# A change to a kernel

A Trainium2 kernel in raw Bass. Each change is traced through the code before it is run; then its result is given, and at the end why.

## The inputs

From the reference program:

~~~python
kernel_name = 'mk_conv_preact_d2_conv_nchw512_r4_cc65c7'
~~~

The reference program's inputs, by name, type and shape:

~~~text
x: float32 [32, 128, 16, 16]
L0_conv_grid1: float32 [128, 12]
L0_conv_base_w1: float32 [16, 128]
L0_conv_spline_w1: float32 [16, 128, 8]
L0_conv_scaler1: float32 [16, 128]
L0_conv_grid2: float32 [16, 12]
L0_conv_base_w2: float32 [128, 16]
L0_conv_spline_w2: float32 [128, 16, 8]
L0_conv_scaler2: float32 [128, 16]
L1_conv_w_pw1: float32 [256, 128]
L1_conv_w_pw2: float32 [128, 256]
L1_conv_star_scale: float32 [1]
L1_conv_star_bias: float32 [1]
L1_conv_rw_fc1_w: float32 [64, 128, 1, 1]
L1_conv_rw_fc1_b: float32 [64]
L1_conv_rw_conv_w: float32 [64, 64, 1, 1]
L1_conv_rw_conv_b: float32 [64]
L1_conv_rw_fc2_w: float32 [1024, 64, 1, 1]
L1_conv_rw_fc2_b: float32 [1024]
L1_conv_sp_fc1_w: float32 [64, 128, 3, 3]
L1_conv_sp_fc1_b: float32 [64]
L1_conv_sp_fc2_w: float32 [1024, 64, 3, 3]
L1_conv_sp_fc2_b: float32 [1024]
L1_conv_complex_weights: float32 [16, 9, 4, 2]
L1_conv_spatial_weights: float32 [16, 16, 4]
~~~

## The kernel

This version passes the check below. Parts that the changes do not touch are left out, as marked.

~~~python
from contextlib import ExitStack
import numpy as np
import concourse.bass as bass
from concourse import mybir
F32 = mybir.dt.float32
F16 = mybir.dt.float16
BF16 = mybir.dt.bfloat16
I32 = mybir.dt.int32
ALU = mybir.AluOpType
ACT = mybir.ActivationFunctionType
AX = mybir.AxisListType.X
P = 128
NB = 32
C = 128
SIDE = 16
HW = SIDE * SIDE
MED = 2 * C
NF = 4
HID = 64
TAPS = 9
KH = 16
KNOTS = 12
ORDER = 3
NK = KNOTS - 1 - ORDER
GROUP = 4
EPS = 1e-5
FMAX = 3.4028235e38
IT = 4
NIT = NB // IT
PAIRS = 5
GROUPS = 6
LEFT_PART = [0, 0, 0, 1, 1, 2]
RIGHT_PART = [0, 1, 2, 0, 1, 0]
BLOCK = 32
LOOP = 7
X_CHUNKS = 8
HALF = NB // 2
NPAIR = HALF // 2
def pair_tap(p):
    return min(2 * p, TAPS - 2)
def slots():
    inner = range(1, SIDE // 2)
    half = SIDE // 2
    found = [((0, 0), (0, half)), ((half, 0), (half, half))]
    for first in (0, 1):
        for ky in range(first, SIDE, 2):
            found += [((ky, kx), (ky, kx)) for kx in inner]
        for ky in range(first, half, 2):
            if ky:
                found += [((ky, kx), (ky, kx)) for kx in (0, half)]
    assert len(found) == P
    return found
def constants():
    half = SIDE // 2
    fs = half + 1
    ident = np.eye(P)
    group = np.kron(np.eye(P // GROUP), np.full((GROUP, GROUP), 1.0 / GROUP))
    h, w = np.divmod(np.arange(HW), SIDE)
    forward = np.zeros((P, 2, 2, 64))
    inverse = np.zeros((2, 64, 2, P))
    sym = np.zeros((SIDE, fs, 2, 2, P))
    for n, (fa, fb) in enumerate(slots()):
        odd, col = divmod(n, 64)
        real = fa != fb
        for part, (ky, kx) in enumerate((fa, fb)):
            angle = 2 * np.pi * (ky * h + kx * w) / SIDE
            wave = np.cos(angle) if real or part == 0 else -np.sin(angle)
            forward[:, odd, part, col] = wave[:P] / SIDE
            inverse[part, col, odd] = wave[:P] * (1 if real else 2) / SIDE
            re_im = 0 if real else part
            if real or kx not in (0, half):
                sym[ky, kx, re_im, part, n] = 1
            else:
                sym[ky, kx, re_im, part, n] = 0.5
                sym[(SIDE - ky) % SIDE, kx, re_im, part, n] = 0.5 if re_im == 0 else -0.5
    sym = sym.reshape(2, SIDE * fs // 2, 2, 2 * P).transpose(1, 0, 2, 3).reshape(SIDE * fs // 2, -1)
    return {
        "ident": ident, "group": group, "apart": ident - group, "forward": forward.reshape(P, -1),
        "inverse": inverse.reshape(P, -1), "sym": sym,
    }
class Steps:
    def __init__(self, eng, sem):
        self.eng, self.sem, self.base, self.n = eng, sem, 0, 0
    def did(self, ins):
        ins.then_inc(self.sem, 1)
        self.n += 1
    def settle(self):
        self.eng.wait_ge(self.sem, self.base + self.n)
    def then(self, ins):
        self.did(ins)
        self.settle()
    def enter(self, start, i, per):
        self.base, self.n = start + i * per, 0
    def leave(self, start, rounds, per):
        assert self.n == per, self.n
        self.base, self.n = start + rounds * per, 0
EARLY = {"ident": P, "group": P, "apart": P, "grid1": KNOTS, "spline1": NK * KH, "base1": KH, "scaler1": KH}
KAN2 = {"grid2": KNOTS, "spline2": NK * C, "base2": C, "scaler2": C}
LATER = {"conv": TAPS * HID, "rw1": HID, "pw1": MED, "rwc": P, "pw2": MED, "logit_bias": 32, "hidden_bias": 3,
         "star": 2, "forward": 4 * 64, "inverse": 2 * P, "pixel_filters": 2 * NF}
SYM = {"sym": 4 * 2 * P, "filters": 2 * 2 * NF}
def columns(pack, name):
    lo = sum(list(pack.values())[:list(pack).index(name)])
    return slice(lo, lo + pack[name])
def build(nc, x, early, kan2, later, sym, branch_r, branch_s, out):
    ctx = ExitStack()
    with ctx:
        def sb(name, shape, dt=F32):
            return ctx.enter_context(nc.sbuf_tensor(name, shape, dt))
        def ps(name, shape, dt=F32):
            return ctx.enter_context(nc.psum_tensor(name, shape, dt))
        def sem(name):
            return ctx.enter_context(nc.semaphore(name))
# ... lines 114 to 119 left out
        def of(tensor, pack, name):
            return tensor[:, columns(pack, name)]
# ... lines 122 to 126 left out
        rwc_t = of(later_sb, LATER, "rwc")
# ... lines 128 to 172 left out
        r1 = sb("r1", [P, 512])
        s_all = sb("s_all", [P, NIT, 2, SIDE, SIDE])
        r2 = sb("r2", [P, 2, HW], BF16)
        r2_sum = sb("r2_sum", [P, NIT, 2])
# ... lines 177 to 200 left out
        bank = [ps(f"bank{n}", [P, 512])[:, :] for n in range(8)]
# ... lines 202 to 220 left out
        rw1_done, conv_done, rwc_done = sem("rw1_done"), sem("conv_done"), sem("rwc_done")
        r1_ready, s1_ready, r2_ready = sem("r1_ready"), sem("s1_ready"), sem("r2_ready")
        sums_ready, logits_done, copied, turned, soft_in, soft_exp = (sem(n) for n in (
            "sums_ready", "logits_done", "copied", "turned", "soft_in", "soft_exp"))
# ... lines 225 to 227 left out
        dft_done, xt_done, w_done, spec_ready, sw_ready = (sem(n) for n in (
            "dft_done", "xt_done", "w_done", "spec_ready", "sw_ready"))
        terms_ready, prod_ready, qt_ready, y_done, y_ready = (sem(n) for n in (
            "terms_ready", "prod_ready", "qt_ready", "y_done", "y_ready"))
        sp_done, sp_added, folded_done, folded_ready, waves_ready, fin_ready, stored = (sem(n) for n in (
            "sp_done", "sp_added", "folded_done", "folded_ready", "waves_ready", "fin_ready", "stored"))
        def one(ap, n):
            if isinstance(n, int):
                return ap[:, n]
            return ap[:, bass.ds(n, 1)].squeeze(1)
        def half_of(half):
            return slice(half * HALF, (half + 1) * HALF)
        def pixels(t):
            return t.rearrange("p k (h w) -> p k h w", w=SIDE)
        def of_part(half, part, last):
            rows = rt_cols[:, half].rearrange("p m (q g f) b -> p (m q) g (f b)", q=4, f=NF)
            first = LEFT_PART.index(part)
            return rows[:, :, first, :] if last is None else rows[:, :, first + 1:last + 1, :]
# ... lines 246 to 251 left out
            def load(n):
                sp.dma_start(x_all[:, n * k:(n + 1) * k, :],
                             x[n * k:(n + 1) * k].rearrange("b c h w -> c b (h w)")).then_inc(in_x[n], 16)
# ... lines 255 to 281 left out
            def places(half, layer):
                n = (C, KH)[layer]
                images = half_of(half)
                pool.wait_ge(inv_ready, 2)
                pool.wait_ge(dist_ready[half], layer + 1)
                for k in range(1, ORDER + 1):
                    m = KNOTS - k
                    pool.tensor_tensor(k_rel[0:n, k - 1, 0:m, images], k_dist[0:n, 0:m, images],
                                       k_inv[0:n, layer, k - 1, 0:m].unsqueeze(2).broadcast_to([n, m, HALF]), ALU.mult).then_inc(rel_ready[half], 1)
# ... lines 291 to 312 left out
            def products(i):
                pool.wait_ge(terms_ready, 3 * i + 3)
                if not isinstance(i, int) or i >= 1:
                    pool.wait_ge(y_done, i)
                halved = [t[:, :, :, :].rearrange("p m a (o s) -> p m a o s", o=2) for t in (t_re, t_im)]
                pool.tensor_tensor(prod[:, :, :, 0, :], halved[0][:, :, 0], halved[1][:, :, 1], ALU.subtract).then_inc(prod_ready, 1)
                pool.tensor_tensor(prod[:, :, :, 1, :], halved[0][:, :, 1], halved[1][:, :, 0], ALU.add).then_inc(prod_ready, 1)
            def unfold(i):
                pool.wait_ge(folded_ready, 2 * i + 2)
                if not isinstance(i, int) or i >= 1:
                    pool.wait_ge(fin_ready, i)
                pool.tensor_tensor(waves[:, 0, :], folded[:, 0, :], folded[:, 1, :], ALU.add).then_inc(waves_ready, 1)
                pool.tensor_tensor(waves[:, 1, :], folded[:, 0, :], folded[:, 1, :], ALU.subtract).then_inc(waves_ready, 1)
                pool.wait_ge(waves_ready, 2 * i + 2)
                pool.wait_ge(sp_added, i + 1)
                pool.tensor_tensor(one(x_all, i), one(x_all, i), waves[:, :, :].rearrange("p u s -> p (u s)"), ALU.add).then_inc(fin_ready, 1)
# ... lines 329 to 336 left out
        def _(act):
            act.dma_start(kan2_sb[:, :], kan2).then_inc(in_kan2, 16)
            tables = Steps(act, tables_set)
            def ahead(function):
                tables.settle()
                tables.did(act.activation(scratch[:, :], eps[:, 0:1], function))
            act.wait_ge(const_set, 1)
            ahead(ACT.Sqrt)
            def deviation(half, n):
                act.wait_ge(const_set, 1)
                act.wait_ge(var_ready[half], n)
                act.activation(small[:, 0, half_of(half)], gm_var[half], ACT.Sqrt, bias=eps[:, 0:1]).then_inc(std_ready[half], 1)
            def sigmoid_sum(half, layer):
                n, sums = ((KH, kan_hid), (C, kan_out))[layer]
                act.wait_ge(kan_done[half], layer + 1)
                act.activation(k_in[0:n, 1, half_of(half)], sums[half][0:n, :], ACT.Sigmoid).then_inc(kan_sig[half], 1)
            def sigmoid_in(half, layer):
                n = (C, KH)[layer]
                act.wait_ge(kan_in[half], layer + 1)
                act.activation(k_in[0:n, 1, half_of(half)], k_in[0:n, 0, half_of(half)], ACT.Sigmoid).then_inc(kan_sig[half], 1)
# ... lines 357 to 370 left out
            def z_high(it, images=range(IT)):
                for k in images:
                    b = it * IT + k
                    act.activation(z_all[:, b, 0, :], x_all[:, b, :], ACT.Identity,
                                   bias=coef[:, 3, b:b + 1], scale=coef[:, 2, b:b + 1]).then_inc(zh_ready[it], 1)
            def route_hidden(it):
                act.wait_ge(rw1_done, it + 1)
                if it >= 1:
                    act.wait_ge(rwc_done, it)
                act.activation(r1[:, :], bank[2 + it % 2], ACT.Relu, bias=bias_col[:, 1:2], scale=w_max[:, 1:2]).then_inc(r1_ready, 1)
            def conv_hidden(it):
                act.wait_ge(conv_done, it + 1)
                for j in range(2):
                    act.activation(s_all[:, it, j].rearrange("p h w -> p (h w)"), bank[it % 2][:, j * HW:(j + 1) * HW], ACT.Relu,
                                   bias=bias_col[:, 0:1], scale=w_max[:, 0:1], accum_out=win[:, 1, 1, it, j:j + 1]).then_inc(s1_ready, 1)
            def second_hidden(it):
                act.wait_ge(rwc_done, it + 1)
                if it >= 1:
                    act.wait_ge(r2_ready, 2 * it)
                for j in range(2):
                    act.activation(r2[:, j, :], bank[5 + it % 2][:, j * HW:(j + 1) * HW], ACT.Relu,
                                   bias=bias_col[:, 2:3], accum_out=r2_sum[:, it, j:j + 1]).then_inc(r2_ready, 1)
            act.wait_ge(coef_ready[0], 1)
            z_high(0, (0, 1))
            z_high(1)
            z_high(2)
            route_hidden(0)
            z_high(3)
            deviation(1, 1)
            conv_hidden(0)
            act.wait_ge(filt_done, 2)
            act.activation(filters[:, :], bank[4].bitcast(BF16)[:, 0:512], ACT.Identity).then_inc(filt_ready, 1)
            second_hidden(0)
            sigmoid_in(1, 0)
            route_hidden(1)
            conv_hidden(1)
            second_hidden(1)
            sigmoid_sum(1, 0)
            sigmoid_in(1, 1)
            route_hidden(2)
            conv_hidden(2)
            second_hidden(2)
            sigmoid_sum(1, 1)
            ahead(ACT.Sqrt)
# ... lines 415 to 419 left out
            conv_hidden(3)
            second_hidden(3)
            z_high(5)
            route_hidden(4)
            conv_hidden(4)
            second_hidden(4)
            def logits_copy(half):
                act.wait_ge(logits_done, half + 1)
                if half:
                    act.wait_ge(turned, 1)
                act.activation(by_image[:, :, :].rearrange("p s m -> p (s m)"), bank[7 - 7 * half], ACT.Identity).then_inc(copied, 1)
            def exponentials(half):
                act.wait_ge(soft_in, half + 1)
                act.activation(logit, logit, ACT.Exp).then_inc(soft_exp, 1)
            def repeated_part(half, part):
                act.wait_ge(rt_ready, 3 * half + part + 1)
                copies = of_part(half, part, (2, 4)[part])
                act.activation(copies, of_part(half, part, None).unsqueeze(2).broadcast_to(list(copies.shape)), ACT.Identity).then_inc(rt_dup, 1)
            def relu_square(i):
                act.wait_ge(v_done, i + 1)
                if not isinstance(i, int) or i >= 1:
                    act.wait_ge(sq_ready, i)
                act.activation(relu_v[:, :], bank[0], ACT.Relu, scale=w_max[:, 2:3]).then_inc(relu_ready, 1)
                act.wait_ge(relu_ready, i + 1)
                if not isinstance(i, int) or i >= 1:
                    act.wait_ge(xp_ready, i)
                act.activation(sq_v[:, :], relu_v[:, :], ACT.Square).then_inc(sq_ready, 1)
            def spectrum(i):
                act.wait_ge(dft_done, i + 1)
                if not isinstance(i, int) or i >= 1:
                    act.wait_ge(terms_ready, 3 * i)
                act.activation(spec[:, :, :, :].rearrange("p m a s -> p (m a s)"), bank[2], ACT.Identity).then_inc(spec_ready, 1)
            def spatial_mix(i):
                act.wait_ge(w_done, i + 1)
                if not isinstance(i, int) or i >= 1:
                    act.wait_ge(qt_ready, i)
                act.activation(swt[:, :, :], mixed_pixel, ACT.Identity).then_inc(sw_ready, 1)
            def route_copy(n):
                act.wait_ge(rt_done, n + 1)
                if not isinstance(n, int) or n >= 1:
                    act.wait_ge(w_done, 2 * n)
                act.activation(route[:, :, :], bank[7][:, 0:2 * P].rearrange("p (m c) -> p m c", m=2), ACT.Identity).then_inc(rt_out, 1)
            def y_copy(i):
                act.wait_ge(y_done, i + 1)
                if not isinstance(i, int) or i >= 1:
                    act.wait_ge(folded_done, i)
                act.activation(y_sb[:, :, :].rearrange("p a d -> p (a d)"), bank[1][:, 0:2 * C], ACT.Identity).then_inc(y_ready, 1)
            def folded_copy(i):
                act.wait_ge(folded_done, i + 1)
                if not isinstance(i, int) or i >= 1:
                    act.wait_ge(waves_ready, 2 * i)
                act.activation(folded[:, 0, :], bank[7][:, 2 * P:3 * P], ACT.Identity,
                               bias=one(coef[:, 1, :].unsqueeze(2), i)).then_inc(folded_ready, 1)
                act.activation(folded[:, 1, :], bank[7][:, 3 * P:], ACT.Identity).then_inc(folded_ready, 1)
            logits_copy(0)
            z_high(6)
            exponentials(0)
            route_hidden(5)
            conv_hidden(5)
            second_hidden(5)
            z_high(7)
            repeated_part(0, 0)
            repeated_part(0, 1)
            route_hidden(6)
            conv_hidden(6)
            second_hidden(6)
            relu_square(0)
            route_copy(0)
            route_hidden(7)
            spectrum(0)
            relu_square(1)
            conv_hidden(7)
            spatial_mix(0)
            second_hidden(7)
            def round_of(i, pair, j, between=None):
                relu_square(i + 2)
                spectrum(i + 1)
                spatial_mix(i + 1)
                if j == 0:
                    route_copy(pair + 1)
                if between:
                    between()
                y_copy(i)
                folded_copy(i)
            round_of(0, 0, 0)
            round_of(1, 0, 1)
            round_of(2, 1, 0)
            round_of(3, 1, 1, lambda: logits_copy(1))
            round_of(4, 2, 0)
            round_of(5, 2, 1)
            exponentials(1)
            round_of(6, 3, 0)
# ... lines 512 to 530 left out
        def _(dve):
# ... lines 532 to 540 left out
            def inverses(layer, n, grid):
                for k in range(1, ORDER + 1):
                    steps.did(tt(k_den[0:n, layer, k - 1, 0:KNOTS - k], grid[:, k:KNOTS], grid[:, 0:KNOTS - k], ALU.subtract))
                steps.settle()
                for k in range(1, ORDER + 1):
                    last = dve.reciprocal(k_inv[0:n, layer, k - 1, 0:KNOTS - k], k_den[0:n, layer, k - 1, 0:KNOTS - k])
                    if k < ORDER:
                        steps.did(last)
                last.then_inc(inv_ready, 1)
# ... lines 550 to 552 left out
            def statistics(start, stop):
                k = NB // X_CHUNKS
                for b in range(start, stop):
                    if b % k == 0:
                        dve.wait_ge(in_x[b // k], 16)
                    dve.bn_stats(stats[:, b, :], x_all[:, b, :]).then_inc(stats_in[b // HALF], 1)
# ... lines 559 to 573 left out
            def group_spread(half, n):
                images = half_of(half)
                dve.wait_ge(gm_out[half], n)
                steps.did(dve.tensor_scalar(t6[:, images], gm_dev[half], (0.5, 1.0)[n - 1], None, ALU.mult))
                if n == 1:
                    steps.did(dve.tensor_scalar(g_mean[:, images], gm_mean[half], 0.5, None, ALU.mult))
                else:
                    steps.did(tt(g_mean[:, images], coef[:, 1, images], gm_mean[half], ALU.subtract))
                steps.settle()
                steps.then(tt(t4[:, images], t6[:, images], t6[:, images], ALU.mult))
                tt(t5[:, images], t4[:, images], var[:, images], ALU.add).then_inc(gm_in[half], 1)
            def inverse_deviation(half, n):
                images = half_of(half)
                dve.wait_ge(std_ready[half], n)
                steps.then(dve.reciprocal(small[:, 7, images], small[:, 0, images]))
            def kan_input(half):
                images = half_of(half)
                inverse_deviation(half, 1)
                steps.then(tt(t1[:, images], t6[:, images], small[:, 7, images], ALU.mult))
                steps.did(tt(nan_mask[:, images], t1[:, images], t1[:, images], ALU.is_equal))
                steps.then(dve.tensor_scalar(t2[:, images], t1[:, images], FMAX, -FMAX, ALU.min, ALU.max))
                dve.copy_predicated(k_in[:, 0, images], nan_mask[:, images], t2[:, images]).then_inc(kan_in[half], 1)
                dve.wait_ge(kan_in[half], 1)
# ... lines 597 to 618 left out
            def kan_hidden(half):
                images = half_of(half)
                dve.wait_ge(kan_sig[half], 2)
                tt(k_in[0:KH, 0, images], kan_hid[half][0:KH, :], k_in[0:KH, 1, images], ALU.mult).then_inc(kan_in[half], 1)
                dve.wait_ge(kan_in[half], 2)
            def image_coefficients(half):
                ca, cb = (coef[:, n, half_of(half)] for n in range(2))
                images = half_of(half)
                dve.wait_ge(kan_sig[half], 4)
                steps.then(tt(t1[:, images], k_in[:, 1, images], small[:, 7, images], ALU.mult))
                steps.did(tt(t2[:, images], t6[:, images], t1[:, images], ALU.mult))
                steps.then(dve.tensor_scalar(ca, t1[:, images], 1.0, None, ALU.add))
                tt(mean[:, images], t2[:, images], mean[:, images], ALU.add).then_inc(gm_in[half], 1)
                steps.did(dve.scalar_tensor_tensor(out=cb, in0=g_mean[:, images], scalar=-1.0, in1=t1[:, images], op0=ALU.mult, op1=ALU.mult))
                steps.then(tt(t3[:, images], ca, ca, ALU.mult))
                steps.did(tt(var[:, images], t3[:, images], var[:, images], ALU.mult))
                steps.settle()
            def z_coefficients(half):
                images = half_of(half)
                ca, cb, cza, czb = (coef[:, n, images] for n in range(4))
                inverse_deviation(half, 2)
                steps.did(tt(cza, ca, small[:, 7, images], ALU.mult))
                tt(czb, g_mean[:, images], small[:, 7, images], ALU.mult).then_inc(coef_ready[half], 1)
                dve.wait_ge(coef_ready[half], 1)
                steps.settle()
# ... lines 644 to 647 left out
            for n, span in enumerate(spans):
                dve.tensor_reduce(maxima[:, n:n + 1], later_sb[:, span], AX, ALU.max, apply_absolute_value=True).then_inc(max_cols, 1)
            kan_input(0)
            kan_layer(0, 0)
            dve.wait_ge(max_rows, 1)
            steps.then(dve.tensor_reduce(maxima_t[:, 0:1], bank[0][0:3, 128:256], AX, ALU.max))
            dve.tensor_scalar(maxima_d[:, :], ident[0:3, 0:3], maxima_t[:, 0:1], None, ALU.mult).then_inc(max_diag, 1)
            kan_hidden(0)
            dve.wait_ge(max_done, 1)
# ... lines 657 to 665 left out
            def z_high(it, images):
                for k in images:
                    b = it * IT + k
                    dve.tensor_scalar(z_all[:, b, 0, :], x_all[:, b, :], coef[:, 2, b:b + 1], coef[:, 3, b:b + 1],
                                      ALU.mult, ALU.add).then_inc(zh_ready[it], 1)
            def z_low(it):
                for k in range(IT):
                    b = it * IT + k
                    steps.did(dve.tensor_scalar(z32[:, k, :], x_all[:, b, :], coef[:, 2, b:b + 1], coef[:, 3, b:b + 1], ALU.mult, ALU.add))
                steps.settle()
                dve.wait_ge(zh_ready[it], IT)
                images = slice(it * IT, (it + 1) * IT)
                tt(z_all[:, images, 1, :], z32[:, :, :], z_all[:, images, 0, :], ALU.subtract).then_inc(zl_ready, 1)
            def edges(lo, hi):
                dve.wait_ge(s1_ready, 2 * hi)
                flat = s_all[:, lo:hi].rearrange("p n j h w -> p (n j) h w")
                r, c = (t[:, lo:hi].rearrange("p n j e -> p (n j) e") for t in (rows, cols_sum))
                steps.did(dve.tensor_reduce(r, flat[:, :, 0:SIDE:SIDE - 1, :], AX, ALU.add))
                steps.did(dve.tensor_reduce(c, flat[:, :, :, 0:SIDE:SIDE - 1].rearrange("p n h e -> p n e h"), AX, ALU.add))
                steps.did(dve.tensor_copy(corners[:, lo:hi].rearrange("p n j a e -> p (n j) a e"),
                                          flat[:, :, 0:SIDE:SIDE - 1, 0:SIDE:SIDE - 1]))
            def windows(half):
                its = slice(half * NIT // 2, (half + 1) * NIT // 2)
                steps.settle()
                sums = win[:, :, :, its, :]
                bar = bars[:, :, :, its, :]
                total = sums[:, 1, 1]
                r, c = rows[:, its], cols_sum[:, its]
                for k, e in ((0, 1), (2, 0)):
                    steps.did(tt(sums[:, 1, k], total, c[:, :, :, e], ALU.subtract))
                    steps.did(tt(sums[:, k, 1], total, r[:, :, :, e], ALU.subtract))
                    for ex in range(2):
                        steps.did(tt(bar[:, e, ex], r[:, :, :, e], corners[:, its, :, e, ex], ALU.subtract))
                steps.settle()
                for k, e in ((0, 1), (2, 0)):
# ... lines 701 to 723 left out
            windows(0)
            def image_sums(half):
                dve.wait_ge(zeroed, 4)
                if half:
                    dve.wait_ge(logits_done, 1)
                dve.wait_ge(win_done, half + 1)
                steps.settle()
                its = slice(half * NIT // 2, (half + 1) * NIT // 2)
                dve.wait_ge(r2_ready, 2 * its.stop)
                win_b = win_p[:, :, :].rearrange("p q (n g j) -> p q n g j", g=2, j=2)[:, :, its]
                taps = win[:, :, :, :, :].rearrange("p a b n j -> p (a b) n j")[:, :, its]
                r2_b = r2_p[:, :].rearrange("p (n g j) -> p n g j", g=2, j=2)[:, its]
                for g in range(2):
                    rows_g = slice(HID * g, HID * g + HID)
                    for u in range(2):
                        rows_u = slice(HID * u, HID * u + HID)
                        dve.tensor_scalar(win_b[rows_u, 0:4, :, g, :], taps[rows_g, u:8:2], 1.0 / HW, None, ALU.mult).then_inc(sums_ready, 1)
                    dve.tensor_scalar(win_b[HID:P, 4, :, g, :], taps[rows_g, 8], 1.0 / HW, None, ALU.mult).then_inc(sums_ready, 1)
                    dve.tensor_scalar(r2_b[:, :, g, :], r2_sum[rows_g, its, :], 1.0 / HW, None, ALU.mult).then_inc(sums_ready, 1)
            by_filter = logit.rearrange("p (q f) b -> p q f b", f=NF)
            over = [P, 8, NF, NPAIR]
            sm = rt_max[:, 0]
            def logits(half):
                dve.wait_ge(turned, half + 1)
                tt(logit, bank[7 - 7 * half][:, 0:16 * HALF].rearrange("p (t b) -> p t b", b=NPAIR),
                   bias_t.unsqueeze(2).broadcast_to([P, 32, NPAIR]), ALU.add).then_inc(logits_read, 1)
            def centred(half):
                dve.wait_ge(logits_read, half + 1)
                steps.then(dve.tensor_reduce(sm, by_filter.rearrange("p q f b -> p q b f"), AX, ALU.max))
                tt(by_filter, by_filter, sm.unsqueeze(2).broadcast_to(over), ALU.subtract).then_inc(soft_in, 1)
            def routing(half):
                dve.wait_ge(soft_exp, half + 1)
                steps.then(dve.tensor_reduce(sm, by_filter.rearrange("p q f b -> p q b f"), AX, ALU.add))
                steps.then(dve.reciprocal(rt_max[:, 1], sm))
                steps.then(tt(by_filter, by_filter, rt_max[:, 1].unsqueeze(2).broadcast_to(over), ALU.mult))
            def routing_part(half, part):
                own = of_part(half, part, None)
                left = rt_res.rearrange("p (q f) b -> p q (f b)", f=NF)
                src = left if part else logit.rearrange("p (q f) b -> p q (f b)", f=NF)
                if part == 0:
                    dve.wait_ge(rt_zeroed, 1)
                dve.tensor_copy(own, src).then_inc(rt_ready, 1)
                if part < 2:
                    dve.wait_ge(rt_ready, 3 * half + part + 1)
                    steps.then(tt(left, src, own, ALU.subtract))
            def halves(i, p):
                dve.wait_ge(sq_ready, i + 1)
                if not isinstance(i, int) or i >= 2:
                    dve.wait_ge(xt_done, i - 1)
                dve.tensor_scalar(xp[p].rearrange("p t m -> p (t m)"), sq_v, star[:, 0:1],
                                  star[:, 1:2], ALU.mult, ALU.add).then_inc(xp_ready, 1)
                dve.wait_ge(xp_ready, i + 1)
                if not isinstance(i, int) or i >= 1:
                    dve.wait_ge(dft_done, i)
                    dve.wait_ge(eo_ready, i)
# ... lines 779 to 781 left out
            def terms(i):
                dve.wait_ge(spec_ready, i + 1)
                dve.wait_ge(w_done, i + 1)
                if not isinstance(i, int) or i >= 1:
                    dve.wait_ge(prod_ready, 2 * i)
                wide_shape = [P, 2, 2, P - 2]
                tt(t_re[:, :, :, 2:P], spec[:, :, :, 2:P], mixed_slot[:, :, 0, 2:P].unsqueeze(2).broadcast_to(wide_shape), ALU.mult).then_inc(terms_ready, 1)
                tt(t_im[:, :, :, 2:P], spec[:, :, :, 2:P], mixed_slot[:, :, 1, 2:P].unsqueeze(2).broadcast_to(wide_shape), ALU.mult).then_inc(terms_ready, 1)
                tt(t_re[:, :, :, 0:2], spec[:, :, :, 0:2], mixed_slot[:, :, :, 0:2], ALU.mult).then_inc(terms_ready, 1)
            def spatial(i):
                dve.wait_ge(sw_ready, i + 1)
                dve.wait_ge(xt_done, i + 1)
                if not isinstance(i, int) or i >= 1:
                    dve.wait_ge(sp_done, i)
                tt(qt[:, :, :], bank[5].rearrange("p (m s) -> p m s", m=2), swt[:, :, :], ALU.mult).then_inc(qt_ready, 1)
            def finish(i):
                dve.wait_ge(sp_done, i + 1)
                dve.scalar_tensor_tensor(out=one(x_all, i), in0=one(x_all, i), scalar=one(coef[:, 0, :].unsqueeze(2), i),
                                         in1=bank[6][:, 0:HW], op0=ALU.mult, op1=ALU.add).then_inc(sp_added, 1)
            image_sums(0)
            z_low(5)
# ... lines 803 to 815 left out
            def round_of(i, p):
                halves(i + 2, p)
                terms(i + 1)
                spatial(i + 1)
                finish(i)
# ... lines 821 to 862 left out
        def _(pe):
            mm = pe.matmul
            def turn(dst, src, n):
                return pe.transpose(dst, src, ident[0:n, 0:n])
            def group_means(half, n):
                pe.wait_ge(gm_in[half], 2 * n - 1)
                src = (small[:, 1, half_of(half)], mean[:, half_of(half)])[n - 1]
                for dst, w in ((gm_dev[half], apart), (gm_mean[half], group)):
                    last = mm(dst, w, src, start=True, stop=True)
                last.then_inc(gm_out[half], 1)
            def group_variances(half, n):
                pe.wait_ge(gm_in[half], 2 * n)
                mm(gm_var[half], group, small[:, 6, half_of(half)], start=True, stop=True).then_inc(var_ready[half], 1)
            def kan_sums(half, layer):
                n, w, dst, outputs = ((C, kan1_t, kan_hid[half], KH), (KH, kan2_t, kan_out[half], C))[layer]
                pe.wait_ge(kan_w_ready, 2)
                for k in range(NK + 1):
                    if k in (0, NK):
                        pe.wait_ge(kan_rhs[half], 2 * layer + 1 + k // NK)
                    for o in range(0, outputs, 32):
                        outs = slice(o, min(o + 32, outputs))
                        last = mm(dst[outs, :], w[:, k, outs], k_rhs[0:n, k, half_of(half)], start=(k == 0), stop=(k == NK))
                last.then_inc(kan_done[half], 1)
            def stir(n):
                for _ in range(n):
                    mm(bank[1][:, 0:P], group, ident, start=True, stop=True)
            pe.wait_ge(in_early, 16)
            pe.wait_ge(in_x[2], 16)
# ... lines 891 to 896 left out
            for part in range(2):
                for k in range(4):
                    u, c = divmod(k, 2)
                    last = mm(bank[5][:, part * NF:(part + 1) * NF], sym_sb[:, u, c, part * P:(part + 1) * P],
                              cw_sb[:, u, c:2 * NF:2], start=(k == 0), stop=(k == 3))
            last.then_inc(filt_done, 1)
# ... lines 903 to 907 left out
            pe.wait_ge(const_set, 3)
            mm(bank[0][:, 256:259], ones[:, :], maxima_d[:, :], start=True, stop=True).then_inc(max_done, 1)
            stir(16)
            kan_sums(0, 1)
# ... lines 912 to 920 left out
            def taps(it, n, lo=0, hi=TAPS + 1):
                u = it % 2
                w, part = passes[n]
                if n == 0 and lo == 0:
                    pe.wait_ge(zh_ready[it], IT)
                    if it >= 2:
                        pe.wait_ge(r1_ready, it - 1)
                        pe.wait_ge(s1_ready, 2 * it - 2)
                        pe.wait_ge(r2_ready, 2 * it - 2)
                if part == 1 and lo == 0:
                    pe.wait_ge(zl_ready, it + 1)
                order = [TAPS] + ([*around, centre] if n == 2 else [centre, *around])
                for t in order[lo:hi]:
                    dy, dx = (t // 3 - 1, t % 3 - 1) if t < TAPS else (0, 0)
                    rows_in, cols_in = (slice(max(d, 0), SIDE + min(d, 0)) for d in (dy, dx))
                    rows_out, cols_out = (slice(max(-d, 0), SIDE + min(-d, 0)) for d in (dy, dx))
                    for g in range(2):
                        b = it * IT + 2 * g
                        dst = pixels(bank[2 + u if t == TAPS else u][HID * g:HID * g + HID, :].rearrange("p (k s) -> p k s", k=2))
                        last = mm(dst[:, :, rows_out, cols_out], w[:, t, :], pixels(z_all[:, b:b + 2, part, :])[:, :, rows_in, cols_in],
                                  start=(n == 0 and t in (TAPS, centre)), stop=(n == 2 and t in (TAPS, centre)))
                    if n == 2 and t == TAPS:
                        last.then_inc(rw1_done, 1)
                    if n == 2 and t == centre:
                        last.then_inc(conv_done, 1)
            def second_pointwise(it):
                pe.wait_ge(r1_ready, it + 1)
                mm(bank[5 + it % 2], rwc_t, r1[:, :], start=True, stop=True).then_inc(rwc_done, 1)
            taps(0, 0)
            taps(0, 1)
            taps(0, 2, 0, 3)
            group_means(1, 1)
            taps(0, 2, 3)
            second_pointwise(0)
            pe.wait_ge(filt_cols, 2 * GROUPS)
            for n in range(4):
                last = pe.transpose(bank[4].bitcast(BF16)[:, n * P:(n + 1) * P], f_cols[:, n, :], ident_b[:, :])
            last.then_inc(filt_done, 1)
            taps(1, 0, 0, 5)
            group_variances(1, 1)
            taps(1, 0, 5)
            taps(1, 1)
            taps(1, 2)
            second_pointwise(1)
            taps(2, 0, 0, 7)
            kan_sums(1, 0)
# ... lines 967 to 983 left out
            def logits(half):
                pe.wait_ge(in_branch, 32)
                pe.wait_ge(sums_ready, 8 * (half + 1))
                for p in range(PAIRS):
                    for f in range(NF):
                        mm(bank[7 - 7 * half][NB * f:NB * f + NB, 0:MED], win_p[:, p, :], sp_t[:, p, f, :],
                           start=(p == 0), stop=(p == PAIRS - 1))
                for f in range(NF):
                    last = mm(bank[7 - 7 * half][NB * f:NB * f + NB, MED:2 * MED], r2_p[:, :], rwf_t[:, f, :], start=True, stop=True)
                last.then_inc(logits_done, 1)
            def turn_logits(half):
                pe.wait_ge(copied, half + 1)
                dst = bank[7 - 7 * half][:, 0:16 * HALF].rearrange("p (m j s f n) -> p s m j f n", j=2, s=2, f=NF, m=2)
                pick = ident.rearrange("p (f n j) -> p j f n", f=NF, j=2)[:, :, :, half * NPAIR:(half + 1) * NPAIR]
                for s in range(2):
                    for m in range(2):
                        last = mm(dst[:, s, m], by_image[:, s, m * P:(m + 1) * P], pick, start=True, stop=True)
                last.then_inc(turned, 1)
            logits(0)
            taps(5, 0)
            def expand(i):
                if not isinstance(i, int) or i >= 1:
                    pe.wait_ge(relu_ready, i)
                z = one(z_all, i)
                for t in range(2):
                    cols = slice(t * P, (t + 1) * P)
                    for n, (part, w) in enumerate(((0, pw1_h), (1, pw1_h), (0, pw1_l))):
                        last = mm(bank[0][:, t * MED:(t + 1) * MED], z[:, part, cols], w, start=(n == 0), stop=(n == 2))
                last.then_inc(v_done, 1)
            def transform(i, p):
                pe.wait_ge(eo_ready, i + 1)
                if not isinstance(i, int) or i >= 1:
                    pe.wait_ge(spec_ready, i)
                dst = bank[2].rearrange("p (m a s) -> p m a s", m=2, a=2)
                for odd in range(2):
                    for m in range(2):
                        last = mm(dst[:, m, :, 64 * odd:64 * odd + 64], eo[:, odd, m * P:(m + 1) * P], forward[:, odd, :, :],
                                  start=True, stop=True)
                last.then_inc(dft_done, 1)
                if not isinstance(i, int) or i >= 1:
                    pe.wait_ge(qt_ready, i)
                for m in range(2):
                    for t in range(2):
                        last = turn(bank[5][:, m * HW + t * P:m * HW + (t + 1) * P], xp[p][:, t, m * P:(m + 1) * P], P)
                last.then_inc(xt_done, 1)
            def mix(i, pair, j):
                pe.wait_ge(rt_out, pair + 1)
                if not isinstance(i, int) or i >= 1:
                    pe.wait_ge(terms_ready, 3 * i)
                    pe.wait_ge(sw_ready, i)
                for m in range(2):
                    for s in range(2):
                        start = BLOCK * (2 * j + s)
                        last = mm(bank[3 + s][:, m * HW:(m + 1) * HW], route[start:start + BLOCK, m, :],
                                  filters[start:start + BLOCK, (1 - s) * HW:(2 - s) * HW], start=True, stop=True)
                last.then_inc(w_done, 1)
            def turn_route(n, half):
                if isinstance(n, int) and n == 0:
                    pe.wait_ge(rt_ready, 3)
                    pe.wait_ge(rt_dup, 2)
                if not isinstance(n, int) or n >= 1:
                    pe.wait_ge(rt_out, n)
                if not isinstance(n, int) or n >= 2:
                    pe.wait_ge(folded_ready, 4 * (n - 1))
                for m in range(2):
                    last = mm(bank[7][:, m * P:(m + 1) * P], one(rt_cols[:, half, m].rearrange("p r b -> p b r"), n - half * NPAIR),
                              ident_b[:, :], start=True, stop=True)
                last.then_inc(rt_done, 1)
            def reduce(i):
                pe.wait_ge(prod_ready, 2 * i + 2)
                if not isinstance(i, int) or i >= 1:
                    pe.wait_ge(y_ready, i)
                for odd in range(2):
                    for m in range(2):
                        last = mm(bank[1][:, odd * C:(odd + 1) * C], prod[:, m, odd].rearrange("p a s -> p (a s)"), pw2_t[:, m, :],
                                  start=(m == 0), stop=(m == 1))
                last.then_inc(y_done, 1)
            def compose(i, turned_routes):
                pe.wait_ge(qt_ready, i + 1)
                if not isinstance(i, int) or i >= 1:
                    pe.wait_ge(sp_added, i)
                for m in range(2):
                    last = mm(bank[6][:, 0:HW], pw2_t[:, m, :], qt[:, m, :], start=(m == 0), stop=(m == 1))
                last.then_inc(sp_done, 1)
                pe.wait_ge(y_ready, i + 1)
                pe.wait_ge(rt_out, turned_routes)
                if not isinstance(i, int) or i >= 1:
                    pe.wait_ge(folded_ready, 2 * i)
                for odd in range(2):
                    last = mm(bank[7][:, (2 + odd) * P:(3 + odd) * P], y_sb[:, odd, :], inverse[:, odd, :], start=True, stop=True)
                last.then_inc(folded_done, 1)
            turn_logits(0)
            taps(5, 1)
            taps(5, 2)
            second_pointwise(5)
            for n in range(3):
                taps(6, n)
            second_pointwise(6)
            taps(7, 0)
            pe.wait_ge(s1_ready, 2 * (NIT - 1))
            expand(0)
            taps(7, 1)
            pe.wait_ge(logits_read, 1)
            turn_route(0, 0)
            taps(7, 2, 0, 5)
            pe.wait_ge(r1_ready, NIT - 1)
            pe.wait_ge(r2_ready, 2 * NIT - 2)
            transform(0, 0)
            expand(1)
            taps(7, 2, 5)
            second_pointwise(7)
            pe.wait_ge(filt_ready, 1)
            mix(0, 0, 0)
            def round_of(i, pair, j, half=0, between=None):
                if isinstance(i, int) and i == 0:
                    transform(1, 1)
                    expand(2)
                else:
                    if isinstance(i, int) and i == 4:
                        pe.wait_ge(copied, 2)
                    if isinstance(i, int) and i == 5:
                        pe.wait_ge(logits_read, 2)
                    expand(i + 2)
                    transform(i + 1, 1 - j)
                mix(i + 1, pair + j, 1 - j)
                if j == 0:
                    turn_route(pair + 1, half)
                if between:
                    between()
                if isinstance(i, int) and i == 0:
                    pe.wait_ge(s1_ready, 2 * NIT)
                reduce(i)
                if isinstance(i, int) and i == 0:
                    pe.wait_ge(r2_ready, 2 * NIT)
                compose(i, pair + 2)
            def logits_between():
                pe.wait_ge(relu_ready, 6)
                logits(1)
            def turn_between():
                pe.wait_ge(relu_ready, 7)
                turn_logits(1)
# ... lines 1125 to 1128 left out
            with pe.Fori(0, 4) as k:
                for n in range(4):
                    round_of(4 * k + HALF - 2 + n, 2 * k + NPAIR - 1 + n // 2, n % 2, 1)
            transform(NB - 1, 1)
            mix(NB - 1, NPAIR * 2 - 1, 1)
            reduce(NB - 2)
            compose(NB - 2, NB // 2)
            reduce(NB - 1)
            compose(NB - 1, NB // 2)
def packed(pack, rows, parts):
    assert list(parts) == list(pack)
    flat = [np.reshape(parts[name], (rows, pack[name])) for name in pack]
    return np.ascontiguousarray(np.concatenate(flat, axis=1))
def layout(inputs):
    given = {name.split("_conv_", 1)[-1]: np.asarray(a) for name, a in inputs.items()}
    con = {name: a.astype(np.float32) for name, a in constants().items()}
    twice = lambda a: np.concatenate([a, a])
    rwc = np.zeros((P, P), np.float32)
    rwc[:HID, :HID] = rwc[HID:, HID:] = given["rw_conv_w"][:, :, 0, 0].T
    early = packed(EARLY, P, {
        "ident": con["ident"], "group": con["group"], "apart": con["apart"], "grid1": given["grid1"],
        "spline1": given["spline_w1"].transpose(1, 2, 0), "base1": given["base_w1"].T, "scaler1": given["scaler1"].T,
    })
    kan2 = packed(KAN2, KH, {
        "grid2": given["grid2"], "spline2": given["spline_w2"].transpose(1, 2, 0),
        "base2": given["base_w2"].T, "scaler2": given["scaler2"].T,
    })
    later = packed(LATER, P, {
        "conv": given["sp_fc1_w"].reshape(HID, C, TAPS).transpose(1, 2, 0), "rw1": given["rw_fc1_w"][:, :, 0, 0].T,
        "pw1": given["w_pw1"].T, "rwc": rwc, "pw2": given["w_pw2"].reshape(C, 2, P).transpose(2, 1, 0),
        "logit_bias": np.concatenate([given["sp_fc2_b"], given["rw_fc2_b"]]).reshape(2, NF, 2, P)[:, :, :, None].transpose(4, 2, 3, 0, 1).repeat(2, axis=2),
        "hidden_bias": np.stack([twice(given[n]) for n in ("sp_fc1_b", "rw_fc1_b", "rw_conv_b")], axis=1),
        "star": np.broadcast_to(np.concatenate([given["star_scale"], given["star_bias"]]), (P, 2)),
        "forward": con["forward"], "inverse": con["inverse"],
        "pixel_filters": given["spatial_weights"].reshape(2, P, NF).transpose(1, 0, 2),
    })
    sym = packed(SYM, 72, {
        "sym": con["sym"], "filters": given["complex_weights"].reshape(2, 72, 2 * NF).transpose(1, 0, 2),
    })
    branch_r = given["rw_fc2_w"][:, :, 0, 0].T
    by_tap = given["sp_fc2_w"].reshape(NF * MED, HID, TAPS).transpose(2, 1, 0)
    branch_s = np.stack([by_tap[pair_tap(p):pair_tap(p) + 2].reshape(2 * HID, NF * MED) for p in range(PAIRS)], axis=1)
    return {"x": given["x"], "early": early, "kan2": kan2, "later": later, "sym": sym,
            "branch_r": np.ascontiguousarray(branch_r), "branch_s": branch_s.reshape(P, -1)}
def kernel(**inputs):
    import concourse.bacc as bacc
    from concourse.bass_utils import run_bass_kernel_spmd
    nc = bacc.Bacc("TRN2", target_bir_lowering=False, num_devices=1)
    arrays, args = {}, []
    for name, a in layout(inputs).items():
        arrays[f"in_{name}"] = a = np.ascontiguousarray(a)
        args.append(nc.dram_tensor(f"in_{name}", a.shape, mybir.dt.from_np(a.dtype), kind="ExternalInput").ap())
    args.append(nc.dram_tensor("out_0", (NB, C, SIDE, SIDE), F32, kind="ExternalOutput").ap())
    build(nc, *args)
    r = run_bass_kernel_spmd(nc, [arrays], core_ids=[0])
    return r.results[0]["out_0"]
~~~

## The check

Each version is built for the chip and then run in the instruction-level simulator with its race detector on. The run must end, and the outputs must be finite and agree with the reference within bounds. A version can fail by a data race, a semaphore race, a deadlock, NaN or inf, wrong values, a read of memory that it has not written, or a refusal by the build. The simulator fills memory that was never written with NaN and refuses most reads of bytes that still belong to an earlier tile.

## Change 1, to the kernel above

~~~diff
--- before.py
+++ after.py
@@ -388,7 +388,7 @@
                 if it >= 1:
                     act.wait_ge(r2_ready, 2 * it)
                 for j in range(2):
-                    act.activation(r2[:, j, :], bank[5 + it % 2][:, j * HW:(j + 1) * HW], ACT.Relu,
+                    act.activation(r2[:, j, :], bank[5 + j][:, 0:HW], ACT.Relu,
                                    bias=bias_col[:, 2:3], accum_out=r2_sum[:, it, j:j + 1]).then_inc(r2_ready, 1)
             act.wait_ge(coef_ready[0], 1)
             z_high(0, (0, 1))
@@ -739,7 +739,7 @@
                         rows_u = slice(HID * u, HID * u + HID)
                         dve.tensor_scalar(win_b[rows_u, 0:4, :, g, :], taps[rows_g, u:8:2], 1.0 / HW, None, ALU.mult).then_inc(sums_ready, 1)
                     dve.tensor_scalar(win_b[HID:P, 4, :, g, :], taps[rows_g, 8], 1.0 / HW, None, ALU.mult).then_inc(sums_ready, 1)
-                    dve.tensor_scalar(r2_b[:, :, g, :], r2_sum[rows_g, its, :], 1.0 / HW, None, ALU.mult).then_inc(sums_ready, 1)
+                    dve.tensor_scalar(r2_b[:, :, :, g], r2_sum[rows_g, its, :], 1.0 / HW, None, ALU.mult).then_inc(sums_ready, 1)
             by_filter = logit.rearrange("p (q f) b -> p q f b", f=NF)
             over = [P, 8, NF, NPAIR]
             sm = rt_max[:, 0]
@@ -945,7 +945,14 @@
                         last.then_inc(conv_done, 1)
             def second_pointwise(it):
                 pe.wait_ge(r1_ready, it + 1)
-                mm(bank[5 + it % 2], rwc_t, r1[:, :], start=True, stop=True).then_inc(rwc_done, 1)
+                if it >= 1:
+                    pe.wait_ge(r2_ready, 2 * it)
+                for g in range(2):
+                    rows_g = slice(HID * g, HID * g + HID)
+                    for k in range(2):
+                        last = mm(bank[5 + g][HID * k:HID * k + HID, 0:HW], rwc_t[rows_g, HID * k:HID * k + HID], r1[rows_g, k * HW:(k + 1) * HW],
+                                  start=True, stop=True)
+                last.then_inc(rwc_done, 1)
             taps(0, 0)
             taps(0, 1)
             taps(0, 2, 0, 3)
@@ -1144,7 +1151,7 @@
     con = {name: a.astype(np.float32) for name, a in constants().items()}
     twice = lambda a: np.concatenate([a, a])
     rwc = np.zeros((P, P), np.float32)
-    rwc[:HID, :HID] = rwc[HID:, HID:] = given["rw_conv_w"][:, :, 0, 0].T
+    rwc[:HID, :HID] = rwc[HID:, HID:] = rwc[:HID, HID:] = rwc[HID:, :HID] = given["rw_conv_w"][:, :, 0, 0].T
     early = packed(EARLY, P, {
         "ident": con["ident"], "group": con["group"], "apart": con["apart"], "grid1": given["grid1"],
         "spline1": given["spline_w1"].transpose(1, 2, 0), "base1": given["base_w1"].T, "scaler1": given["scaler1"].T,
~~~

### Trace

1. The diff, hunk by hunk.
 - `second_hidden` (ACT): the source changes from `bank[5 + it % 2]`, half `j`, to `bank[5 + j][:, 0:HW]`. Each `it` now reads both bank 5 and bank 6.
 - `image_sums` (DVE): the destination becomes `r2_b[:, :, :, g]`.
 - `second_pointwise` (PE): one full matmul becomes four K=64, M=64, N=256 matmuls into banks 5 and 6, with an added `r2_ready >= 2*it` wait. One `rwc_done` increment remains.
 - `layout`: all four 64x64 blocks of `rwc` now hold the weight.

2. Is the arithmetic still right? `r1` holds image 4*it+2g+k at rows 64g and columns 256k. The new product for (g,k) is `rwc_t[rows_g, 64k:64k+64].T @ r1[rows_g, k]`, placed in bank 5+g at rows 64k. Block (1,0), for example, is rows 64:128 and columns 0:64, which the `layout` hunk fills by `rwc[HID:, :HID]`. ACT with j=0 reads bank 5, so `r2_sum[64k.., it, j]` is image 2j+k. DVE then writes `r2_b[p, n, G, K=g] = r2_sum[rows_K, n, G]`. With the layout `(n g j)` that is index 4n+2G+K. Shapes are [64, its, 2] on both sides, so the mapping holds.

3. Are the operands legal? Both operands start at partition 0 or 64 on the same rows, and outputs start at 0 or 64. Row tile 0 writes only bank 5 and row tile 64 only bank 6. The Trainium skill's PSUM page forbids different row tiles in one bank at once, while different column tiles in one bank on disjoint partitions are allowed. `start=True` clears bits in the written quadrants only: k=0 takes quadrants 0-1 and k=1 takes quadrants 2-3. Nothing accumulates. This closes.

4. Does `rwc_done` cover all four matmuls? It sits on the last, and matmuls finish in program order as the skill's TensorE page states. `route_hidden(it)` waits for `rwc_done >= it` before overwriting `r1`, so that count is unchanged.

5. Can the added wait hang? For it=1 it needs `r2_ready >= 2`, from `second_hidden(0)`, which needs `rwc_done >= 1` and comes after the `filt_done >= 2` wait. PE issues both earlier. For it=7 it needs 14, from `second_hidden(6)`, which ACT issues before `relu_square(0)`; PE had already waited for 14 ahead of `transform(0, 0)`. No cycle. The wait also protects banks 5 and 6 from overwriting before the previous ACT read.

6. Bank use at it=0: bank 5 was already taken after the filter sums. Bank 6 is now written one iteration earlier. The placement of the `gm_*` and `kan_*` views is left out. Formerly the iterations alternated whole-bank writes of 5 and 6 while `group_variances(1, 1)` and `kan_sums(1, 0)` were still running, but the unseen lines do not let a full claim be made.

7. The last trip, it=7. Formerly it used bank 6 alone; now it uses bank 5 as well. PE program order near the end is: `pe.wait_ge(r2_ready, 2 * NIT - 2)`, `transform(0, 0)`, `expand(1)`, `taps(7, 2, 5)`, `second_pointwise(7)`, `mix(0, 0, 0)`. `transform(0, 0)` writes `turn(bank[5][:, m * HW + t * P:...])`, that is all 512 columns of bank 5, and increments `xt_done` to 1. Then `second_pointwise(7)` writes `bank[5][0:128, 0:256]`. Has the reader of the transposes finished by then?

8. The reader is `spatial(0)` on DVE: it waits `sw_ready >= 1` and `xt_done >= 1`, then reads all of `bank[5]`. `sw_ready` comes from `spatial_mix(0)`, which waits `w_done >= 1`, which `mix(0, 0, 0)` increments. That mix stands after `second_pointwise(7)` on PE, and matmuls complete in order. So on every schedule `spatial(0)` reads columns 0:256 (the m=0 half) after they hold pointwise results. Image 0's spatial branch would be wrong, with finite numbers.

9. Is the ACT read of that bank ordered with its neighbours? ACT order is `conv_hidden(7)`, `spatial_mix(0)`, `second_hidden(7)`. The increment of `sw_ready` that releases `spatial(0)` comes before `second_hidden(7)` is issued. ACT then reads `bank[5]` at j=0 while DVE may read the same bank. The skill's PSUM page says such a ScalarE and VectorE pair on one bank and quadrant collides, reads against reads included.

10. The next PE write of bank 5 is `transform(1, 1)`, first in `round_of(0)`. Its waits are `eo_ready >= 2`, `spec_ready >= 1` and `qt_ready >= 1`. `spec_ready` 1 comes from `spectrum(0)`, before `second_hidden(7)` on ACT. `eo_ready` 2 follows `halves(1)`, which needs `sq_ready >= 2` from `relu_square(1)`, also before it. `qt_ready` 1 comes from `spatial(0)`, released by `spatial_mix(0)`, before it again. `mix(0,0,0)` adds only `rt_out` and `filt_ready`. The wait that would cover it, `pe.wait_ge(r2_ready, 2 * NIT)`, stands after `reduce(0)`, ahead of `compose(0)`, and protects bank 6 only. So the transposes into bank 5 and ACT's read of `bank[5][:, 0:HW]` have no printed order.

11. A possible closure: if DVE ran `image_sums(1)`, which waits `r2_ready >= 16`, before `spatial(0)`, `qt_ready` would carry the order. Those DVE lines (803 to 815) are left out. PE's separate `r2_ready` wait in round 0 indicates that `qt_ready` does not imply it.

12. Weighing. The overwrite of step 8 is certain, and would show only at the final comparison. The unordered bank 5 accesses of steps 9 and 10 stand in the same rounds and would be reported by the race detector while the run is still going. The forecast is a data race on bank 5 between `second_hidden(7)` and `spatial(0)` or `transform(1, 1)`, with wrong values for image 0 as the fallback.

Verdict before the run: it fails with a data race (chance of passing: 3 in 100).

### Result

The version failed with a data race.

~~~text
PsumBankConflict: PSUM bank conflict (core 0): DVE READ(bank5) and the earlier Activation READ(bank5) both use PSUM bank 5, partitions 0-31, and nothing orders them: the earlier instruction is Activation instruction #101 and engine DVE is only synchronized with Activation instructions through #100.
Prior Instruction I-404 : ACT Activation wait:S[r2_ready]>=14 out=[dt.bfloat16@r2_set:[[512, 128], [1, 256]], dt.float32@r2_sum_set+14:[[16, 128], [1, 1]]] in=[dt.float32@bank5_set:[[512, 128], [1, 256]], dt.float32@later_sb_set+1314:[[1837, 128], [1, 1]], 1, 0] func=ActivationFunctionType.Relu  update:S[r2_ready]++1
Current Instruction I-1229 : DVE TensorTensor wait:S[xt_done]>=1 out=[dt.float32@qt_set:[[512, 128], [1, 512]]] in=[dt.float32@bank5_set:[[512, 128], [1, 512]], dt.float32@swt_set:[[512, 128], [1, 512]]] op=AluOpType.mult  update:S[qt_ready]++1
~~~

## Trying a fix

Step 9 found it: I-404, `second_hidden(7)` at `r2_ready` 14, and I-1229, `spatial(0)`, both read bank 5; steps 8 and 10 add the overwrite and the unordered later write. The repair must finish pointwise 7 and its ACT reads before the first transposes.

~~~diff
--- before.py
+++ after.py
@@ -487,9 +487,9 @@
             route_copy(0)
             route_hidden(7)
+            second_hidden(7)
             spectrum(0)
             relu_square(1)
             conv_hidden(7)
             spatial_mix(0)
-            second_hidden(7)
             def round_of(i, pair, j, between=None):
                 relu_square(i + 2)
@@ -1095,9 +1095,9 @@
             taps(7, 2, 0, 5)
             pe.wait_ge(r1_ready, NIT - 1)
-            pe.wait_ge(r2_ready, 2 * NIT - 2)
+            second_pointwise(7)
+            pe.wait_ge(r2_ready, 2 * NIT)
             transform(0, 0)
             expand(1)
             taps(7, 2, 5)
-            second_pointwise(7)
             pe.wait_ge(filt_ready, 1)
             mix(0, 0, 0)
~~~

`r2_ready` 16 now precedes `transform(0, 0)`, whose `xt_done` carries that order to `spatial(0)`, and the transposes are no longer overwritten. The `rw1_done` 8 that `route_hidden(7)` needs comes from `taps(7, 2, 0, 5)`, still earlier on PE, so no wait cycle appears. `r1_ready` 8 still precedes `mix(0, 0, 0)` on bank 3. The remaining risk is a later, hidden fault or a dependence in left-out DVE lines; both seem unlikely. Chance of passing: 88 in 100.

The patched version passed the check.

The run confirms that the patched version passes; it was not run on a chip. The patch cures the fault and keeps all four hunks. It orders more than bank 5 needs: the bank 2 matmuls of `transform(0, 0)`, `expand(1)` and `taps(7, 2, 5)` now wait for both ACT reads too. Only the turns of `transform(0, 0)` into bank 5 need the order. With the patched ACT order they alone could come after `second_pointwise(7)` and the `r2_ready` wait (not run). The word "must" in the try is too strong, since the order could also run the other way, with `spatial(0)` finished before pointwise 7 writes bank 5 (not run).

## Why change 1 failed

Any two engines that touch one PSUM bank and quadrant need an order, reads against reads included; the Trainium skill's PSUM page states it. Before the change, bank 5's last pointwise trip was it=6, whose ACT reads `pe.wait_ge(r2_ready, 2 * NIT - 2)` covered ahead of `transform(0, 0)`, while it=7 used bank 6 alone. The change puts it=7 in bank 5 as well, and `second_hidden(7)` reads it after `spatial_mix(0)` has released `spatial(0)`, with no wait that orders the two reads.

On a chip, overlapping ScalarE and VectorE reads raise `PSUM_COLLISION` and return wrong data. The overwritten transposes give wrong values regardless of timing (not run).

The trace in hindsight. The forecast was right. Steps 8 and 9 decided it, and both hold; the message names the pair of step 9.

Step 6 stayed open on left-out lines; the patched version keeps the four-matmul `second_pointwise`, so the check found no conflict there. Step 11 rested partly on a guess about the left-out DVE lines; the message, synchronized only through #100, settles it for `spatial(0)`. Step 10's pair, the transposes of `transform(1, 1)` against the ACT read, was not reported; in the patched version the `r2_ready` wait ahead of `transform(0, 0)` orders it. The overwrite of step 8 is gone as well, since `second_pointwise(7)` now comes before the transposes.

To carry over. When a change moves a producer and its reader onto a PSUM bank that they did not use on some trips, trace those trips, the last one above all, against every other use of that bank that can come near them. Look both for overwritten data and for accesses by two engines to one bank and quadrant that nothing orders, reads included.
